# A change to a kernel

A Trainium2 kernel in raw Bass for eight cores. Each change is traced through the code before it is run; then its result is given, and at the end why.

## The inputs

From the reference program:

~~~python
kernel_name = 'mk_macaron_d1_jaxref_4096_70c49c'
~~~

The reference program's inputs, by name, type and shape, before any split over the cores:

~~~text
L0_attn_x: float32 [2, 4096, 4096]
L0_attn_Wq: float32 [4096, 4096]
L0_attn_Wk: float32 [128, 4096]
L0_attn_Wv: float32 [128, 4096]
L0_attn_Wo: float32 [4096, 4096]
L0_ffn_W_base: float32 [4096, 4096]
L0_ffn_b_base: float32 [4096]
L0_ffn_W_router: float32 [8, 4096]
L0_ffn_A: float32 [8, 16, 4096]
L0_ffn_B: float32 [8, 4096, 16]
~~~

## The kernel

This version passes the check below. Parts that the changes do not touch are left out, as marked.

~~~python
import numpy as np
import concourse.bass as bass
import concourse.mybir as mybir
from concourse.bass_utils import run_bass_kernel_spmd
from contextlib import ExitStack
F32 = mybir.dt.float32
BF16 = mybir.dt.bfloat16
AX = mybir.AxisListType
ALU = mybir.AluOpType
ACT = mybir.ActivationFunctionType
D = 4096
NC = 32
H = 32
DH = 128
OWN = 1024
EXT = 1536
NKC = EXT // 128
SCALE = 1.0 / float(np.sqrt(128.0))
EPS = 1e-5
AW = 56784
def resh(ap, shape):
    names = [chr(97 + i) for i in range(len(shape))]
    return ap.rearrange("p (" + " ".join(names) + ") -> p " + " ".join(names),
                        **{n: s for n, s in zip(names, shape)})
class Region:
    def __init__(self, t, off, words):
        self.t, self.off, self.end = t, off, off + words
    def f32(self, words, shape=None):
        o = self.off
        self.off += words
        assert self.off <= self.end, (self.off, self.end)
        ap = self.t[:, o:o + words]
        return resh(ap, shape) if shape else ap
    def bf16(self, n, shape=None):
        ap = self.f32((n + 1) // 2).bitcast(BF16)
        return resh(ap, shape) if shape else ap
    def sub(self, words):
        o = self.off
        self.off += words
        assert self.off <= self.end, (self.off, self.end)
        return Region(self.t, o, words)
    def again(self):
        return Region(self.t, self.off, self.end - self.off)
def program(T):
    nc = bass.Bass("TRN2", target_bir_lowering=False, dynamic_dma_scratch_size=2048)
    dt = lambda n, s, d=F32, k="ExternalInput": nc.dram_tensor(n, s, d, kind=k).ap()
# ... lines 47 to 66 left out
    E = ctx.enter_context
    arena = E(nc.sbuf_tensor("arena", [128, AW], F32))
    PS = E(nc.psum_tensor("PS", [128, 4096], F32))
    bank = lambda b: PS[:, b * 512:(b + 1) * 512]
    bankh = lambda b: PS[:, b * 512:(b + 1) * 512].bitcast(BF16)
    tk = lambda t: slice(t * 512, (t + 1) * 512)
    root = Region(arena, 0, AW)
    cst = root.sub(1488)
    XCR = [root.sub(8192) for _ in range(3)]
    OR = root.sub(16384)
    WR = [root.sub(2048) for _ in range(3)]
    SGR = root.sub(4096)
    KVR = root.sub(4096)
    xc = [r.again().bf16(NC * 512, (NC, 512)) for r in XCR]
# ... lines 81 to 112 left out
    ring4 = [ring_r.again().f32(4096)[:, k * 1024:(k + 1) * 1024] for k in range(4)]
# ... lines 114 to 118 left out
    f1 = dict(ar=f_ar, acc1=accr.f32(1536), acc2=accr.f32(1536))
# ... lines 120 to 133 left out
    OT = OR.again().bf16(2 * H * 512, (2, H, 512))
    x1r = XCR[1].again()
    f2 = dict(ar=x1r.bf16(NC * 136, (NC, 136)), bb=x1r.bf16(D),
              xs=[x1r.f32(512) for _ in range(4)], tmp=[x1r.f32(512) for _ in range(2)],
              hw=x1r.bf16(OWN))
    kv2 = KVR.again()
    f2.update(acc1=kv2.f32(1024), acc2=kv2.f32(1024), sqs=[kv2.f32(512) for _ in range(2)],
              rh=kv2.f32(1024))
    FF = {"f1": f1, "wo": f2, "f2": f2}
# ... lines 143 to 160 left out
    x2s = [up0[:, 4096 + k * 1024:4096 + (k + 1) * 1024] for k in range(4)]
    x2s += [x2v[:, k * 1024:(k + 1) * 1024] for k in range(8)]
    upo = OR.again().f32(8192)
    x2s += [upo[:, k * 1024:(k + 1) * 1024] for k in range(8)]
    xc3 = [xc[0], xc[2]]
    NAMES = ["eye", "cst", "setup", "cast", "rcopy", "pcopy", "hwcopy", "acczero",
             "moments", "sqrt", "normed", "turned", "mturn", "dmul", "hwt", "evac", "acc",
             "mlow", "mrcol", "mhwt", "mk", "mout", "mstat",
             "sq", "meanback", "varback", "ln", "rs1", "tables", "kvhalf", "krope", "vmul", "vdone",
             "mkv", "mvt", "c1v", "c1p", "mq", "rope", "qshift", "qmul", "qadd", "msc", "sig", "mav", "comb", "mtr", "ocopy",
             "c2v", "c2p"]
    NAMES += ["stg%d" % k for k in range(2)] + ["xa%d" % k for k in range(6)] + ["xb%d" % k for k in range(6)]
    NAMES += ["xs%d" % k for k in range(4)] + ["st%d" % k for k in range(4)]
    NAMES += ["rg%d" % k for k in range(8)] + ["ry%d" % k for k in range(20)] + ["cs%d" % k for k in range(2)]
    S = {n: E(nc.semaphore("s_" + n)) for n in NAMES}
    C = {n: 0 for n in NAMES}
    def up(name, key, by=1):
        C[name] += by
        T[name, key] = C[name]
        return S[name], by
    def at(name, key):
        return S[name], T.get((name, key), 1)
    TK, TV, TQ, TO, TF = 32, 33, 34, 66, 98
# ... lines 184 to 188 left out
    HALF = {key: m for m, key in enumerate(halves) if key is not None}
# ... lines 190 to 207 left out
    def half_dst(key):
        k, hf = key
        ch = slice(hf * 16, (hf + 1) * 16)
        if k == "wa":
            return f1["ar"][:, ch, 0:128]
        if k == "wa2":
            return f2["ar"][:, ch, 0:128]
        if k == "bs":
            return resh(f1["bb"], (NC, 128))[:, ch, :]
        if k == "bs2":
            return resh(f2["bb"], (NC, 128))[:, ch, :]
        return wring[k % 3][:, ch, :]
# ... lines 220 to 227 left out
    EV = [("f1",) + p for p in order1] + [("wo",) + p for p in ordero] + [("f2",) + p for p in order2]
    EN = {key: n for n, key in enumerate(EV)}
    MM = [("f1",) + p for p in order1] + [("wo",) + p for p in ordero] + [("f2",) + p for p in prods2]
    MN = {key: n for n, key in enumerate(MM)}
    def bank_of(key):
        base = {"f1": 0, "wo": 96, "f2": 96}[key[0]]
        return (MN[key] - base) % 4
    def before_in_bank(key):
        n = MN[key] - 4
        return MM[n] if n >= 0 and (key[0] != "wo" or n >= 96) else None
    tile_last = {}
    for of in range(32):
        tile_last[of] = ("mk", ("f1", of, 2 if of < 29 else 1))
        tile_last[TO + of] = ("mout", ("wo", of, 1))
        tile_last[TF + of] = ("mk", ("f2", of, 1))
    tile_last[TK] = ("mkv", (1, 0))
    tile_last[TV] = ("mkv", (1, 1))
    for h in range(H):
        tile_last[TQ + h] = ("mq", 2 * h + 1)
    xslot = [4, 5, 1, 2, 0, 1, 2, 0, 1, 2, 0, 3]
    def xhalf(i, n):
        return last_x[n] if i == 11 else xbuf[xslot[i]][:, n * 2048:(n + 1) * 2048]
    x1_seq = [(t, c) for t in (2, 0, 1) for c in range(0, NC, 2)]
    x1_slot = [n % 8 if n < 32 else n % 4 for n in range(48)]
# ... lines 252 to 254 left out
        while nx < 48 and nx - (8 if nx < 36 else 4) <= n:
            x1_after[n].append(nx)
            nx += 1
    x1_of = {}
    for n, (t, c) in enumerate(x1_seq):
        x1_of[(t, c)] = x1_of[(t, c + 1)] = n
    c1 = lambda n: "c1p" if n % 4 == 3 else "c1v"
    MB = {2: (6, 4), 0: (7, 5), 1: (6, 4)}
    x2_seq = [(t, c) for t in range(2) for c in range(0, NC, 2)]
    x2_slot = [n if n < 12 else 12 + (n - 12) % 8 for n in range(32)]
    x2_after, nx = [], 20
    for n in range(32):
        x2_after.append([])
        while nx < 32 and nx - 8 <= n:
            x2_after[n].append(nx)
            nx += 1
    x2_of = {}
    for n, (t, c) in enumerate(x2_seq):
        x2_of[(t, c)] = x2_of[(t, c + 1)] = n
    c2 = lambda n: "c2p" if n % 4 == 3 else "c2v"
    MB2 = {0: (6, 4), 1: (7, 5)}
    NU = 2 * H
    SC_AT = [19, 21, 23, 25, 27, 29]
    SB = [(2,), (3,), (4,), (5,), (0, 1), (6, 7)]
    AV_AT = {14: 0, 16: 1}
    kv_bank = {2: (0, 1), 0: (2, 3), 1: (4, 5)}
    def ext_slot(e):
        return 8 + e if e < 2 else (e - 2 if e < 10 else e)
    def s_col(j, p):
        if 2 <= j <= 5:
            return (j - 2) * 512 + p * 128
        if j < 2:
            return 2048 + j * 256 + p * 128
        return 2560 + (j - 6) * 256 + (p - 2) * 128
    def sc_bank(u, k):
        return 2 + (6 * u + k) % 3
    def sync(sy):
        def half(*key):
            m = HALF[key]
            if m == 11:
                sy.wait_ge(*at("normed", 11))
            elif m >= 2:
                sy.wait_ge(*at("cast", m - 2))
            sy.dma_start(out=stg[m % 2], in_=half_src(key)).then_inc(*up("stg%d" % (m % 2), m, 16))
        def tile(k):
            half(k, 0)
            half(k, 1)
        def landed(*key):
            m = HALF[key]
            sy.wait_ge(*at("stg%d" % (m % 2), m))
        def piece(i):
            k = xslot[i]
            earlier = [j for j in range(i) if xslot[j] == k]
            if earlier:
                sy.wait_ge(*at("normed", earlier[-1]))
            if i == 11:
                sy.wait_ge(*at("cast", HALF[("wa", 1)]))
            sy.dma_start(out=xhalf(i, 0), in_=xp_h[i][:, 0:2048]).then_inc(*up("xa%d" % k, i, 16))
            sy.dma_start(out=xhalf(i, 1), in_=xp_h[i][:, 2048:4096]).then_inc(*up("xb%d" % k, i, 16))
        def come(i):
            sy.wait_ge(*at("xb%d" % xslot[i], i))
        def residual(n):
# ... lines 317 to 320 left out
            if stage == "wo" and n - 96 < 4:
                sy.wait_ge(*at("mq", NU - 1))
            elif n >= 4:
                sy.wait_ge(*at("st%d" % k, n - 4))
# ... lines 325 to 333 left out
            sy.dma_start(out=FF[stage]["xs"][k], in_=src[t, of]).then_inc(*up("xs%d" % k, n, 16))
        def x1_load(n):
            t, c = x1_seq[n]
            k = x1_slot[n]
            earlier = [j for j in range(n) if x1_slot[j] == k]
            if earlier:
                sy.wait_ge(*at(c1(earlier[-1]), earlier[-1]))
            for of in (c, c + 1):
                m = EN["f1", of, t]
                sy.wait_ge(*at("st%d" % (m % 4), m))
            if n < 8:
                sy.wait_ge(*at("hwcopy", ("f1", 2)))
                sy.wait_ge(*at("mturn", (10, 3)))
                sy.wait_ge(*at("normed", 11))
            sy.dma_start(out=resh(ring4[k], (2, 512)), in_=x1h[t, c:c + 2].rearrange("c p n -> p c n")
                         ).then_inc(*up("rg%d" % k, n, 16))
        def x1_loads_behind(first, count):
            for n in range(first, first + count):
                for m in x1_after[n]:
                    x1_load(m)
# ... lines 354 to 405 left out
        def residual1(n):
            if n < 96:
                residual(n)
# ... lines 409 to 423 left out
        x1_loads_behind(26, 3)
        def table(t, j, earlier):
            sy.wait_ge(*at("mk", ("f1", 31, 1)))
            if earlier is not None:
                sy.wait_ge(*at("tables", (earlier, 1)))
            sy.dma_start(out=csr[2 * j], in_=cos_h[t]).then_inc(*up("cs%d" % j, (t, 0), 16))
            sy.dma_start(out=csr[2 * j + 1], in_=sin_h[t]).then_inc(*up("cs%d" % j, (t, 1), 16))
# ... lines 431 to 443 left out
        for n in range(96, 101):
            residual(n)
        def x2_load(n):
            t, c = x2_seq[n]
            k = x2_slot[n]
            if n >= 20:
                sy.wait_ge(*at(c2(n - 8), n - 8))
            for of in (c, c + 1):
                m = EN["wo", of, t]
                sy.wait_ge(*at("st%d" % (m % 4), m))
            if n < 12:
                sy.wait_ge(*at("mtr", NU - 1))
                sy.wait_ge(*at("ocopy", NU - 1))
                sy.wait_ge(*at("comb", (NU - 1, 3)))
                sy.wait_ge(*at("qadd", NU - 1))
                sy.wait_ge(*at("mq", NU - 1))
            else:
                sy.wait_ge(*at("mout", ("wo", 31, 0)))
            sy.dma_start(out=resh(x2s[k], (2, 512)), in_=x2h[t, c:c + 2].rearrange("c p n -> p c n")
                         ).then_inc(*up("ry%d" % k, n, 16))
        def x2_loads_behind(first, count):
            for n in range(first, first + count):
                for m in x2_after[n]:
                    x2_load(m)
        def residualo(n):
            if n < 160:
                residual(n)
# ... lines 471 to 529 left out
    def gpsimd(q):
# ... lines 531 to 535 left out
        def store(stage, of, t, sums=True):
            n = EN[stage, of, t]
            f = FF[stage]
            xs = f["xs"][n % 4]
            dst = {"f1": x1h, "wo": x2h, "f2": out_h}[stage]
            q.wait_ge(*at("evac", n))
            q.dma_start(out=dst[t, of], in_=xs).then_inc(*up("st%d" % (n % 4), n, 16))
            if sums:
                a1 = f["acc1"][:, tk(t)]
                a2 = f["acc2"][:, tk(t)]
                if (stage, t) in last_sum:
                    q.wait_ge(*at("acc", ("a2", last_sum[stage, t])))
                q.tensor_tensor(a1, a1, xs, ALU.add).then_inc(*up("acc", ("a1", n)))
                q.wait_ge(*at("sq", n))
                q.tensor_tensor(a2, a2, f["sqs"][n % 2], ALU.add).then_inc(*up("acc", ("a2", n)))
                last_sum[stage, t] = n
        for of, t in order1[:87]:
            store("f1", of, t)
        def center1(first, count):
            for n in range(first, first + count):
                if n % 4 == 3:
                    t, c = x1_seq[n]
                    q.wait_ge(*at("rg%d" % x1_slot[n], n))
                    q.wait_ge(*at("meanback", ("f1", t)))
                    q.wait_ge(*at("mk", ("f1", 31, t)))
                    q.tensor_tensor(xc[t][:, c:c + 2, :], resh(ring4[x1_slot[n]], (2, 512)),
                                    f1["acc1"][:, tk(t)].unsqueeze(1).broadcast_to([128, 2, 512]),
                                    ALU.subtract).then_inc(*up("c1p", n))
        store("f1", 29, 2, False)
        store("f1", 30, 2, False)
        store("f1", 31, 2, False)
        center1(0, 2)
        store("f1", 29, 0, False)
        center1(2, 5)
        store("f1", 30, 0, False)
        center1(7, 5)
        store("f1", 31, 0, False)
        center1(12, 4)
        store("f1", 29, 1, False)
        center1(16, 5)
        store("f1", 30, 1, False)
        center1(21, 5)
        store("f1", 31, 1, False)
        center1(26, 22)
        for u in range(NU):
            q.wait_ge(*at("qshift", u))
            if u == 0:
                q.wait_ge(*at("tables", (1, 1)))
            q.tensor_tensor(rt2[u % 2], rt2[u % 2], tab[u % 2][1], ALU.mult).then_inc(*up("qmul", u))
            q.wait_ge(*at("qmul", u))
            q.wait_ge(*at("rope", u))
            if u >= 2:
                q.wait_ge(*at("sig", (u - 2, 5)))
            q.tensor_tensor(qrb[u % 2], rt1[u % 2], rt2[u % 2], ALU.add).then_inc(*up("qadd", u))
        q.wait_ge(*at("acczero", "wo"))
        q.drain()
        store("wo", 0, 0)
        store("wo", 0, 1)
        for of in range(1, 29):
            for t in range(2):
                store("wo", of, t)
        def center2(first, count):
            for n in range(first, first + count):
                if n % 4 == 3:
                    t, c = x2_seq[n]
                    q.wait_ge(*at("ry%d" % x2_slot[n], n))
                    q.wait_ge(*at("meanback", ("wo", t)))
                    if n >= 8:
                        q.wait_ge(*at("c2v", 2))
                        q.wait_ge(*at("c2p", 3))
                    if n >= 16:
                        q.wait_ge(*at("c2v", 10))
                        q.wait_ge(*at("c2p", 11))
                    q.tensor_tensor(xc3[t][:, c:c + 2, :], resh(x2s[x2_slot[n]], (2, 512)),
                                    f2["acc1"][:, tk(t)].unsqueeze(1).broadcast_to([128, 2, 512]),
                                    ALU.subtract).then_inc(*up("c2p", n))
        store("wo", 29, 0, False)
        store("wo", 30, 0, False)
        store("wo", 31, 0, False)
        center2(0, 3)
        store("wo", 29, 1, False)
        center2(3, 5)
        store("wo", 30, 1, False)
        center2(8, 5)
        store("wo", 31, 1, False)
        center2(13, 19)
        for of, t in order2:
            store("f2", of, t, False)
        for n in range(220, 224):
            q.wait_ge(*at("st%d" % (n % 4), n))
    def scalar(a):
        def cast(*key, parts=1, behind=None):
# ... lines 628 to 639 left out
        def tile(k, parts=1):
            cast(k, 0, parts=parts)
            cast(k, 1, parts=parts)
        def deviation(i):
            a.wait_ge(*at("moments", i))
            a.activation(std[i % 2], meanvar[i % 2][:, 1:2], ACT.Sqrt, bias=eps4, scale=4.0).then_inc(*up("sqrt", i))
        def turned(i):
            t, p = i // 4, i % 4
            for g in range(4):
                a.wait_ge(*at("mturn", (i, g)))
                a.activation(xc[t][:, 8 * g:8 * g + 8, p * 128:(p + 1) * 128],
                             resh(bankh(6 + g % 2)[:, 0:1024], (8, 128)), ACT.Copy).then_inc(*up("turned", (i, g)))
        def gate(stage, t):
            if stage == "f2":
                a.wait_ge(*at("mrcol", t))
                if t > 0:
                    a.wait_ge(*at("hwt", (stage, t - 1)))
                a.activation(rcol, bank(6)[:, 0:4], ACT.Copy).then_inc(*up("rcopy", t))
            a.wait_ge(*at("dmul", (stage, t)))
            a.activation(p1, dm, ACT.Sigmoid, scale=2.0)
            a.activation(p2, dm, ACT.Sigmoid, scale=-2.0).then_inc(*up("pcopy", (stage, t)))
        def hwcopy(stage, t):
            a.wait_ge(*at("mhwt", (stage, t)))
            a.activation(FF[stage]["hw"][:, tk(t)], bankh(4)[:, 0:512], ACT.Copy).then_inc(*up("hwcopy", (stage, t)))
        def sq(stage, of, t):
            n = EN[stage, of, t]
            f = FF[stage]
            a.wait_ge(*at("evac", n))
            if stage == "wo" and n - 96 < 2:
                a.wait_ge(*at("acczero", "wo"))
            elif n >= 2:
                a.wait_ge(*at("acc", ("a2", n - 2)))
            a.activation(f["sqs"][n % 2], f["xs"][n % 4], ACT.Square).then_inc(*up("sq", n))
        def late(stage, of, t):
            n = EN[stage, of, t]
            f = FF[stage]
            s = f["sqs"][n % 2].bitcast(BF16)
            a.wait_ge(*at("evac", n))
            ps, po, pt = EV[n - 2]
            if po < 29:
                a.wait_ge(*at("acc", ("a2", n - 2)))
            else:
                a.wait_ge(*at("mstat", (ps, pt, po - 29)))
            a.activation(s[:, 0:512], f["xs"][n % 4], ACT.Copy)
            a.activation(s[:, 512:1024], f["xs"][n % 4], ACT.Square).then_inc(*up("sq", n))
        def stat(stage, t, mb):
            f = FF[stage]
            a.wait_ge(*at("mstat", (stage, t, 2)))
            a.activation(f["acc1"][:, tk(t)], bank(mb), ACT.Copy)
            a.activation(f["acc2"][:, tk(t)], bank(mb), ACT.Square).then_inc(*up("meanback", (stage, t)))
        a.dma_start(out=eyef, in_=eye_h).then_inc(*up("eye", 0, 16))
        a.dma_start(out=bh, in_=bb_h).then_inc(*up("cst", 1, 16))
# ... lines 692 to 766 left out
        def rs1(t):
            a2 = f1["acc2"][:, tk(t)]
            a.wait_ge(*at("varback", ("f1", t)))
            a.activation(a2, a2, ACT.Ln, bias=eps1, scale=1.0).then_inc(*up("ln", ("f1", t)))
            a.wait_ge(*at("ln", ("f1", t)))
            a.activation(a2, a2, ACT.Exp, scale=-0.5).then_inc(*up("rs1", t))
# ... lines 773 to 777 left out
        def ocopy(u):
            a.wait_ge(*at("mtr", u))
            if u == 0:
                a.wait_ge(*at("vdone", 1))
                for of, t in ((31, 0), (31, 2), (31, 1), (30, 1), (29, 1)):
                    n = EN["f1", of, t]
                    a.wait_ge(*at("st%d" % (n % 4), n))
                a.wait_ge(*at("c1p", 47))
            a.activation(OT[:, u % 2, u // 2, :], bankh(7)[:, 0:512], ACT.Copy).then_inc(*up("ocopy", u))
        def sigmoid(u, k):
            a.wait_ge(*at("msc", (u, k)))
            if u >= 2:
                a.wait_ge(*at("mav", (u - 2, 3)))
            a.activation(sgb[u % 2][:, k * 512:(k + 1) * 512], bank(sc_bank(u, k)), ACT.Sigmoid,
                         scale=SCALE).then_inc(*up("sig", (u, k)))
        def qshift(u):
            a.wait_ge(*at("rope", u))
            if u >= 2:
                a.wait_ge(*at("qadd", u - 2))
            a.activation(rt2[u % 2][0:64], bank(u % 2)[64:128], ACT.Copy)
            a.activation(rt2[u % 2][64:128], bank(u % 2)[0:64], ACT.Copy).then_inc(*up("qshift", u))
        for u in range(NU):
            qshift(u)
# ... lines 801 to 812 left out
        for of in range(1, 29):
            if of > 1:
                tile(TO + of + 2)
            if of == 4:
                a.wait_ge(*at("mq", NU - 1))
                a.activation(f2["ar"][:, :, 128:136], resh(rst, (NC, 8)), ACT.Copy)
            for t in range(2):
# ... lines 820 to 838 left out
        def rs2(t):
            rh = f2["rh"][:, tk(t)]
            a.wait_ge(*at("varback", ("wo", t)))
            a.activation(rh, f2["acc2"][:, tk(t)], ACT.Ln, bias=eps4, scale=4.0).then_inc(*up("ln", ("wo", t)))
            a.wait_ge(*at("ln", ("wo", t)))
            a.activation(rh, rh, ACT.Exp, scale=-0.5).then_inc(*up("rs1", ("wo", t)))
# ... lines 845 to 858 left out
    def vector(v):
# ... lines 860 to 864 left out
        def moments(i):
            j, k = i % 2, xslot[i]
            for g in range(8):
                if g == 0:
                    v.wait_ge(*at("xa%d" % k, i))
                if g == 4:
                    v.wait_ge(*at("xb%d" % k, i))
                v.bn_stats(stats[j][:, g, :], xhalf(i, g // 4)[:, (g % 4) * 512:(g % 4 + 1) * 512])
            v.drain()
            v.bn_aggr(meanvar[j], stats[j]).then_inc(*up("moments", i))
# ... lines 875 to 910 left out
        def gated(stage, t):
# ... lines 912 to 918 left out
            if (stage, t) != ("f1", 0):
                v.wait_ge(*at("mhwt", (stage, t - 1) if t > 0 else ("f1", 2)))
            for p in range(3):
                v.tensor_tensor(h4[:, p], resh(arv[:, p, 0:128], (8, 16)),
# ... lines 923 to 926 left out
        def evac(stage, of, t):
            key = (stage, of, t)
            n = EN[key]
            f = FF[stage]
            xs = f["xs"][n % 4]
            b = bank(bank_of(key))
            v.wait_ge(*at("mout", key))
            v.wait_ge(*at("xs%d" % (n % 4), n))
            if stage == "wo":
                v.tensor_tensor(xs, b, xs, ALU.add).then_inc(*up("evac", n))
            elif stage == "f1":
                v.scalar_tensor_tensor(xs, b, bh[:, of:of + 1], xs, ALU.add, ALU.add).then_inc(*up("evac", n))
            else:
                if of == 0:
                    v.wait_ge(*at("rs1", ("wo", t)))
                v.tensor_tensor(b, b, f["rh"][:, tk(t)], ALU.mult)
                v.drain()
                v.scalar_tensor_tensor(xs, b, bh[:, of:of + 1], xs, ALU.add, ALU.add).then_inc(*up("evac", n))
        def varback(stage, t, sb):
            a2 = FF[stage]["acc2"][:, tk(t)]
            v.wait_ge(*at("meanback", (stage, t)))
            v.tensor_tensor(a2, bank(sb), a2, ALU.subtract).then_inc(*up("varback", (stage, t)))
        moments(0)
        v.wait_ge(*at("eye", 0))
# ... lines 951 to 977 left out
            evac("f1", of, t)
        for of in range(3, 29):
            for t in range(3):
                evac("f1", of, t)
        def center1(first, count):
            for n in range(first, first + count):
                if n % 4 != 3:
                    t, c = x1_seq[n]
                    v.wait_ge(*at("rg%d" % x1_slot[n], n))
                    if n % 16 == 0:
                        v.wait_ge(*at("meanback", ("f1", t)))
                        v.wait_ge(*at("mk", ("f1", 31, t)))
                    v.tensor_tensor(xc[t][:, c:c + 2, :], resh(ring4[x1_slot[n]], (2, 512)),
                                    bank(MB[t][0]).unsqueeze(1).broadcast_to([128, 2, 512]),
                                    ALU.subtract).then_inc(*up("c1v", n))
        evac("f1", 29, 2)
        evac("f1", 30, 2)
        evac("f1", 31, 2)
        varback("f1", 2, 4)
        center1(0, 2)
        evac("f1", 29, 0)
# ... lines 999 to 1009 left out
        def tables(t, j):
            a2 = f1["acc2"][:, tk(t)]
            v.wait_ge(*at("cs%d" % j, (t, 1)))
            v.wait_ge(*at("rs1", t))
            v.tensor_tensor(tab[t][0], csr[2 * j], a2, ALU.mult)
            v.tensor_tensor(tab[t][1], csr[2 * j + 1], a2, ALU.mult).then_inc(*up("tables", (t, 1)))
            v.drain()
        def rotate(src, tb, r1, r2):
            v.tensor_tensor(r1, src, tb[0], ALU.mult)
            v.tensor_tensor(r2[0:64], src[64:128], tb[1][0:64], ALU.mult)
            return v.tensor_tensor(r2[64:128], src[0:64], tb[1][64:128], ALU.mult)
        def keys(t):
            v.wait_ge(*at("mkv", (t, 0)))
            if t == 2:
                v.wait_ge(*at("c1v", 30))
                v.wait_ge(*at("c1p", 31))
            rotate(bank(kv_bank[t][0]), tab[t], f1["tmp"][0], f1["tmp"][1]).then_inc(*up("kvhalf", (t, 0)))
            v.drain()
            v.tensor_tensor(krb[:, tk(t)], f1["tmp"][0], f1["tmp"][1], ALU.add).then_inc(*up("krope", t))
        def values(t):
            j = t % 2
            v.wait_ge(*at("mkv", (t, 1)))
            if t == 2:
                v.wait_ge(*at("mstat", ("f1", 1, 2)))
            if t == 0:
                v.wait_ge(*at("mvt", 2))
            v.tensor_tensor(vTb[j], bank(kv_bank[t][1]), f1["acc2"][:, tk(t)],
                            ALU.mult).then_inc(*up("vmul", t))
        def values_back(t):
            sl = slice(t * 4, t * 4 + 4)
            v.wait_ge(*at("mvt", t))
            v.tensor_tensor(vext[:, sl, 0:128], resh(bankh(7)[:, 0:512], (4, 128)),
                            vmb[:, sl].unsqueeze(2).broadcast_to([128, 4, 128]), ALU.mult)
            v.tensor_copy(vext[:, sl, 128:129], vmb[:, sl].unsqueeze(2)).then_inc(*up("vdone", t))
        center1(26, 3)
        varback("f1", 1, 4)
# ... lines 1046 to 1062 left out
        values_back(1)
        def rope(u):
            j = u % 2
            v.wait_ge(*at("mq", u))
            if u >= 2:
                v.wait_ge(*at("qadd", u - 2))
            v.tensor_tensor(rt1[j], bank(j), tab[j][0], ALU.mult).then_inc(*up("rope", u))
        def combine(u, p):
            sm = usm[p // 2]
            s0 = bank(5)[:, 128:129]
            win = bass.AP(s0.tensor, s0.offset, [s0.ap[0], (512, 2), (130, 2), (130, 2)])
            Q = (u % 2) * 4 + p
            v.wait_ge(*at("mav", (u, p + 1)))
            v.reduce_sum(resh(sm[:, 0:4], (2, 2)), win, axis=AX.X)
            v.drain()
# ... lines 1078 to 1090 left out
            if u >= 2 and p == 0:
                v.wait_ge(*at("mtr", u - 2))
            for i in range(2):
                v.scalar_tensor_tensor(obf[(u % 2) * 4 + p + i], bank(5 + i)[:, 260:388],
                                       sm[:, 9 + 2 * i:10 + 2 * i], utm[2 * i + 1],
                                       ALU.mult, ALU.add).then_inc(*up("comb", (u, p + i)))
        for u in range(NU + 2):
            if u < NU:
# ... lines 1099 to 1101 left out
            if 1 <= u <= NU:
                combine(u - 1, 0)
        v.wait_ge(*at("mav", (NU - 1, 3)))
        v.memset(f2["acc1"], 0.0)
        v.memset(f2["acc2"], 0.0).then_inc(*up("acczero", "wo"))
        for of, t in ordero[:58]:
            evac("wo", of, t)
        def center2(first, count):
            for n in range(first, first + count):
                if n % 4 != 3:
                    t, c = x2_seq[n]
                    v.wait_ge(*at("ry%d" % x2_slot[n], n))
                    if n % 16 == 0:
                        v.wait_ge(*at("meanback", ("wo", t)))
                    if n == 8:
                        v.wait_ge(*at("c2p", 3))
                    if n == 16:
                        v.wait_ge(*at("c2p", 11))
                    v.tensor_tensor(xc3[t][:, c:c + 2, :], resh(x2s[x2_slot[n]], (2, 512)),
                                    bank(MB2[t][0]).unsqueeze(1).broadcast_to([128, 2, 512]),
                                    ALU.subtract).then_inc(*up("c2v", n))
        evac("wo", 29, 0)
        evac("wo", 30, 0)
        evac("wo", 31, 0)
        varback("wo", 0, 4)
        center2(0, 3)
        evac("wo", 29, 1)
# ... lines 1129 to 1145 left out
    def tensor(t_):
        pe = t_
        def weights(k, c):
            if c == 0:
                pe.wait_ge(*at("cast", HALF[(k, 0)]))
            if c == 16:
                pe.wait_ge(*at("cast", HALF[(k, 1)]))
# ... lines 1153 to 1191 left out
        def rcolumn(t):
            rh = f2["rh"][:, tk(t)]
            pe.wait_ge(*at("rs1", ("wo", t)))
            if t == 1:
                pe.wait_ge(*at("rcopy", 0))
            for p in range(3):
                pe.matmul(bank(6)[:, p:p + 1], rh[0:1, p * 128:(p + 1) * 128], one1[0:1, 0:1], start=True, stop=True)
            pe.matmul(bank(6)[:, 3:4], rh[0:1, 384:512], one1[0:1, 0:1], start=True,
                      stop=True).then_inc(*up("mrcol", t))
        def gtrans(stage, t):
            pe.wait_ge(*at("hwt", (stage, t)))
            for p in range(3):
                pe.transpose(bankh(4)[:, p * 128:(p + 1) * 128], hwt[:, p * 128:(p + 1) * 128], idb)
            pe.transpose(bankh(4)[:, 384:512], hwt[:, 384:512], idb).then_inc(*up("mhwt", (stage, t)))
        def products(key, xct, k, between=None, stop=False, last=True):
            w = wring[k % 3]
            b = bank(bank_of(key))
            prior = before_in_bank(key)
            if prior is not None:
                pe.wait_ge(*at("evac", EN[prior]))
            for c in range(NC):
                weights(k, c)
                mm = pe.matmul(b, w[:, c, :], xct[:, c, :], start=(c == 0), stop=(stop and c == NC - 1))
                if c == NC - 1:
                    mm.then_inc(*up("mout" if stop else "mk", key))
                if between is not None:
                    between(c)
        def bias(key):
            stage, of, t = key
            f = FF[stage]
            if of < 3:
                pe.wait_ge(*at("hwcopy", (stage, t)))
            pe.matmul(bank(bank_of(key)), f["bb"][:, of * 128:(of + 1) * 128], f["hw"][:, tk(t)], start=False,
                      stop=True).then_inc(*up("mout", key))
        def stat(stage, t, n, mb, sb):
            f = FF[stage]
            if n == 0:
                last = EN[stage, 28, t]
                pe.wait_ge(*at("acc", ("a2", last)))
                pe.matmul(bank(mb), onesf, f["acc1"][:, tk(t)], start=True, stop=False)
                pe.matmul(bank(sb), onesf, f["acc2"][:, tk(t)], start=True, stop=False)
            m = EN[stage, 29 + n, t]
            s = f["sqs"][m % 2].bitcast(BF16)
            pe.wait_ge(*at("sq", m))
            pe.matmul(bank(mb), onesb, s[:, 0:512], start=False, stop=(n == 2))
            pe.matmul(bank(sb), onesb, s[:, 512:1024], start=False,
                      stop=(n == 2)).then_inc(*up("mstat", (stage, t, n)))
        def lowranks(t, behind=None):
            for p in range(4):
                lowrank("f1", xc[t], t, p)
                if behind is not None:
                    turn(behind[p], 2 * (p % 2))
                    turn(behind[p], 2 * (p % 2) + 1)
        def turns(i, places):
            def between(c):
                if c in places:
                    turn(i, places.index(c))
            return between
        def group0(of, t, between=None):
            products(("f1", of, t), xc[t], of, between)
# ... lines 1252 to 1266 left out
        def biases(c):
            if c == 7:
                pe.wait_ge(*at("cast", HALF[("bs", 0)]))
                bias(("f1", 0, 0))
                bias(("f1", 1, 0))
# ... lines 1272 to 1290 left out
        def stat1(t, n):
            def between(c):
                if c == 18:
                    if n == 0 and t == 2:
                        pe.wait_ge(*at("turned", (11, 3)))
                        pe.wait_ge(*at("hwcopy", ("f1", 2)))
                        pe.wait_ge(*at("hwt", ("f1", 2)))
                    stat("f1", t, n, *MB[t])
            return between
        def stat11(c):
            if c == 18:
                pe.wait_ge(*at("c1v", 14))
                pe.wait_ge(*at("varback", ("f1", 2)))
                stat("f1", 1, 0, *MB[1])
        def group1(of, t, between=None):
            products(("f1", of, t), xc[t], of, between)
            bias(("f1", of, t))
        group1(29, 2)
# ... lines 1309 to 1316 left out
        def keyval(t, which, between=None):
# ... lines 1318 to 1327 left out
                pe.wait_ge(*at("evac", EN["f1", 31, 1]))
            if (t, which) == (1, 0):
                pe.wait_ge(*at("varback", ("f1", 1)))
            for c in range(NC):
                if c % 2 == 0:
                    n = x1_of[(t, c)]
                    pe.wait_ge(*at(c1(n), n))
                weights(k, c)
                mm = pe.matmul(bank(b), w[:, c, :], xc[t][:, c, :], start=(c == 0), stop=(c == NC - 1))
                if c == NC - 1:
                    mm.then_inc(*up("mkv", (t, which)))
                if between is not None:
                    between(c)
        def vtrans(t):
            pe.wait_ge(*at("vmul", t))
            if t == 2:
                pe.wait_ge(*at("c1v", 30))
                pe.wait_ge(*at("c1p", 31))
            if t == 0:
                pe.wait_ge(*at("vdone", 2))
            if t == 1:
                pe.wait_ge(*at("vdone", 0))
            for p in range(3):
                pe.transpose(bankh(7)[:, p * 128:(p + 1) * 128], vTb[t % 2][:, p * 128:(p + 1) * 128], idb)
            pe.transpose(bankh(7)[:, 384:512], vTb[t % 2][:, 384:512], idb).then_inc(*up("mvt", t))
        def stat12(c):
            if c == 10:
                stat("f1", 1, 1, *MB[1])
            if c == 18:
                stat("f1", 1, 2, *MB[1])
# ... lines 1358 to 1362 left out
        def queries(u, between=None):
            h, hf = u // 2, u % 2
            w = wring[(TQ + h) % 3]
            if u >= 2:
                pe.wait_ge(*at("rope", u - 2))
                pe.wait_ge(*at("qshift", u - 2))
            else:
                pe.wait_ge(*at(*(("kvhalf", (2, 0)) if u == 0 else ("vmul", 2))))
            for c in range(NC):
                if h == 0 and c % 2 == 0:
                    n = x1_of[(hf, c)]
                    pe.wait_ge(*at(c1(n), n))
                weights(TQ + h, c)
                mm = pe.matmul(bank(u % 2), w[:, c, :], xc[hf][:, c, :], start=(c == 0), stop=(c == NC - 1))
                if c == NC - 1:
                    mm.then_inc(*up("mq", u))
                if between is not None:
                    between(c)
        def score(u, k):
# ... lines 1382 to 1384 left out
            if k == 0:
                pe.wait_ge(*at("qadd", u))
            if u == 0 and k < 3:
                pe.wait_ge(*at("vdone", 1))
            else:
                pe.wait_ge(*at("sig", (u, k - 3) if k >= 3 else (u - 1, k + 3)))
            for i, j in enumerate(js):
                s = ext_slot(4 * (u % 2) + j)
# ... lines 1393 to 1395 left out
                if i == len(js) - 1:
                    mm.then_inc(*up("msc", (u, k)))
        def weigh(u, p):
            b = bank(5 + p % 2)
            if p == 0:
                pe.wait_ge(*at("sig", (u, 5)))
            if p >= 2:
                pe.wait_ge(*at("comb", (u, p - 2)))
            elif u > 0:
                pe.wait_ge(*at("comb", (u - 1, p + 2)))
            for i in range(6):
                j = 2 * (p // 2) + i
                o = s_col(j, p)
                mm = pe.matmul(b[:, (i // 2) * 130:(i // 2) * 130 + 130], sgb[u % 2][:, o:o + 128],
                               vext[:, ext_slot(4 * (u % 2) + j), :], start=(i % 2 == 0), stop=(i % 2 == 1))
            mm.then_inc(*up("mav", (u, p)))
        def otrans(u):
            pe.wait_ge(*at("comb", (u, 3)))
            if u > 0:
                pe.wait_ge(*at("ocopy", u - 1))
            for p in range(3):
                pe.transpose(bankh(7)[:, p * 128:(p + 1) * 128], obf[(u % 2) * 4 + p], idb)
            pe.transpose(bankh(7)[:, 384:512], obf[(u % 2) * 4 + 3], idb).then_inc(*up("mtr", u))
        def attend(u):
            def between(c):
                if u >= 1 and c in AV_AT:
                    weigh(u - 1, AV_AT[c])
                if u >= 2 and c == 17:
                    otrans(u - 2)
                if u < NU and c in SC_AT:
                    score(u, SC_AT.index(c))
                if u >= 1 and c == 31:
                    weigh(u - 1, 2)
                    weigh(u - 1, 3)
            return between
# ... lines 1431 to 1435 left out
        for u in range(NU - 1):
            queries(u + 1, attend(u))
        def first(t, u, between):
            pe.wait_ge(*at("ocopy", u - 3))
            pe.wait_ge(*at("rope", u - 2 if t == 1 else u - 1))
            pe.wait_ge(*at("qshift", u - 2 if t == 1 else u - 1))
            w = wring[TO % 3]
            for c in range(NC):
                if c < 31:
                    weights(TO, c)
                    pe.matmul(bank(t), w[:, c, :], OT[:, t, c, :], start=(c == 0), stop=False)
                between(c)
        def last_head(t):
            pe.wait_ge(*at("ocopy", NU - 2 + t))
            pe.matmul(bank(t), wring[TO % 3][:, 31, :], OT[:, t, 31, :], start=False,
                      stop=True).then_inc(*up("mout", ("wo", 0, t)))
# ... lines 1452 to 1455 left out
        def stat2(t, n):
            def between(c):
                if c == 18:
                    if n == 0 and t == 0:
                        pe.wait_ge(*at("sig", (NU - 1, 5)))
                        pe.wait_ge(*at("comb", (NU - 1, 3)))
                    stat("wo", t, n, *MB2[t])
            return between
        for of in range(1, 29):
            for t in range(2):
                if of == 1:
                    pe.wait_ge(*at("sig", (NU - 1, 3 + t)))
                products(("wo", of, t), OT[:, t], TO + of, stop=True)
                if of == 1 and t == 0:
# ... lines 1470 to 1476 left out
        def centred(t, between=None):
            def run(c):
                if between is not None:
                    between(c)
                if c % 2 == 1 and c < 31:
                    n = x2_of[(t, c + 1)]
                    pe.wait_ge(*at(c2(n), n))
            pe.wait_ge(*at(c2(16 * t), 16 * t))
            return run
        def group2(of, t, between=None):
            products(("f2", of, t), xc3[t], TF + of, between)
        group2(0, 0, centred(0, stat2(1, 2)))
        for p in range(4):
            lowrank("f2", xc3[0], 0, p)
# ... lines 1491 to 1519 left out
def build():
    T = {}
    program(T)[1].close()
    known = dict(T)
    made = program(T)
    assert known == T
    return made
def _rope_tables(pos):
    inv = 1.0 / (10000.0 ** (np.arange(0, DH, 2, dtype=np.float32) / np.float32(DH)))
    f = np.outer(pos.astype(np.float32), inv)
    cos = np.zeros((len(pos), DH), dtype=np.float32)
    sin = np.zeros((len(pos), DH), dtype=np.float32)
    cos[:, 0::2] = np.cos(f); cos[:, 1::2] = np.cos(f)
    sin[:, 0::2] = np.sin(f); sin[:, 1::2] = np.sin(f)
    return cos, sin
def _tiles(w):
    o, i = w.shape
    return np.ascontiguousarray(
        w.reshape(o // 128, 128, i // 128, 128).transpose(0, 3, 2, 1)).reshape(o // 128, 128, i)
def kernel(L0_attn_x, L0_attn_Wq, L0_attn_Wk, L0_attn_Wv, L0_attn_Wo,
           L0_ffn_W_base, L0_ffn_b_base, L0_ffn_W_router, L0_ffn_A, L0_ffn_B):
    x = np.asarray(L0_attn_x, np.float32)
    B, S, _ = x.shape
# ... lines 1543 to 1547 left out
        wo=_tiles(f(L0_attn_Wo)),
# ... lines 1549 to 1602 left out
~~~

## The check

Each version is built for the chip and then run in the instruction-level simulator with its race detector on. The run must end, and the outputs must be finite and agree with the reference within bounds. A version can fail by a data race, a semaphore race, a deadlock, NaN or inf, wrong values, a read of memory that it has not written, or a refusal by the build. The simulator fills memory that was never written with NaN and refuses most reads of bytes that still belong to an earlier tile.

## Change 1, to the kernel above

~~~diff
--- before.py
+++ after.py
@@ -167,8 +167,8 @@
              "moments", "sqrt", "normed", "turned", "mturn", "dmul", "hwt", "evac", "acc",
              "mlow", "mrcol", "mhwt", "mk", "mout", "mstat",
              "sq", "meanback", "varback", "ln", "rs1", "tables", "kvhalf", "krope", "vmul", "vdone",
-             "mkv", "mvt", "c1v", "c1p", "mq", "rope", "qshift", "qmul", "qadd", "msc", "sig", "mav", "comb", "mtr", "ocopy",
-             "c2v", "c2p"]
+             "mkv", "mvt", "c1v", "mq", "rope", "qshift", "qmul", "qadd", "msc", "sig", "mav", "comb", "mtr", "ocopy",
+             "c2v"]
     NAMES += ["stg%d" % k for k in range(2)] + ["xa%d" % k for k in range(6)] + ["xb%d" % k for k in range(6)]
     NAMES += ["xs%d" % k for k in range(4)] + ["st%d" % k for k in range(4)]
     NAMES += ["rg%d" % k for k in range(8)] + ["ry%d" % k for k in range(20)] + ["cs%d" % k for k in range(2)]
@@ -258,7 +258,6 @@
     x1_of = {}
     for n, (t, c) in enumerate(x1_seq):
         x1_of[(t, c)] = x1_of[(t, c + 1)] = n
-    c1 = lambda n: "c1p" if n % 4 == 3 else "c1v"
     MB = {2: (6, 4), 0: (7, 5), 1: (6, 4)}
     x2_seq = [(t, c) for t in range(2) for c in range(0, NC, 2)]
     x2_slot = [n if n < 12 else 12 + (n - 12) % 8 for n in range(32)]
@@ -271,7 +270,6 @@
     x2_of = {}
     for n, (t, c) in enumerate(x2_seq):
         x2_of[(t, c)] = x2_of[(t, c + 1)] = n
-    c2 = lambda n: "c2p" if n % 4 == 3 else "c2v"
     MB2 = {0: (6, 4), 1: (7, 5)}
     NU = 2 * H
     SC_AT = [19, 21, 23, 25, 27, 29]
@@ -337,7 +335,7 @@
             k = x1_slot[n]
             earlier = [j for j in range(n) if x1_slot[j] == k]
             if earlier:
-                sy.wait_ge(*at(c1(earlier[-1]), earlier[-1]))
+                sy.wait_ge(*at("c1v", earlier[-1]))
             for of in (c, c + 1):
                 m = EN["f1", of, t]
                 sy.wait_ge(*at("st%d" % (m % 4), m))
@@ -447,7 +445,7 @@
             t, c = x2_seq[n]
             k = x2_slot[n]
             if n >= 20:
-                sy.wait_ge(*at(c2(n - 8), n - 8))
+                sy.wait_ge(*at("c2v", n - 8))
             for of in (c, c + 1):
                 m = EN["wo", of, t]
                 sy.wait_ge(*at("st%d" % (m % 4), m))
@@ -551,32 +549,15 @@
                 last_sum[stage, t] = n
         for of, t in order1[:87]:
             store("f1", of, t)
-        def center1(first, count):
-            for n in range(first, first + count):
-                if n % 4 == 3:
-                    t, c = x1_seq[n]
-                    q.wait_ge(*at("rg%d" % x1_slot[n], n))
-                    q.wait_ge(*at("meanback", ("f1", t)))
-                    q.wait_ge(*at("mk", ("f1", 31, t)))
-                    q.tensor_tensor(xc[t][:, c:c + 2, :], resh(ring4[x1_slot[n]], (2, 512)),
-                                    f1["acc1"][:, tk(t)].unsqueeze(1).broadcast_to([128, 2, 512]),
-                                    ALU.subtract).then_inc(*up("c1p", n))
         store("f1", 29, 2, False)
         store("f1", 30, 2, False)
         store("f1", 31, 2, False)
-        center1(0, 2)
         store("f1", 29, 0, False)
-        center1(2, 5)
         store("f1", 30, 0, False)
-        center1(7, 5)
         store("f1", 31, 0, False)
-        center1(12, 4)
         store("f1", 29, 1, False)
-        center1(16, 5)
         store("f1", 30, 1, False)
-        center1(21, 5)
         store("f1", 31, 1, False)
-        center1(26, 22)
         for u in range(NU):
             q.wait_ge(*at("qshift", u))
             if u == 0:
@@ -594,31 +575,12 @@
         for of in range(1, 29):
             for t in range(2):
                 store("wo", of, t)
-        def center2(first, count):
-            for n in range(first, first + count):
-                if n % 4 == 3:
-                    t, c = x2_seq[n]
-                    q.wait_ge(*at("ry%d" % x2_slot[n], n))
-                    q.wait_ge(*at("meanback", ("wo", t)))
-                    if n >= 8:
-                        q.wait_ge(*at("c2v", 2))
-                        q.wait_ge(*at("c2p", 3))
-                    if n >= 16:
-                        q.wait_ge(*at("c2v", 10))
-                        q.wait_ge(*at("c2p", 11))
-                    q.tensor_tensor(xc3[t][:, c:c + 2, :], resh(x2s[x2_slot[n]], (2, 512)),
-                                    f2["acc1"][:, tk(t)].unsqueeze(1).broadcast_to([128, 2, 512]),
-                                    ALU.subtract).then_inc(*up("c2p", n))
         store("wo", 29, 0, False)
         store("wo", 30, 0, False)
         store("wo", 31, 0, False)
-        center2(0, 3)
         store("wo", 29, 1, False)
-        center2(3, 5)
         store("wo", 30, 1, False)
-        center2(8, 5)
         store("wo", 31, 1, False)
-        center2(13, 19)
         for of, t in order2:
             store("f2", of, t, False)
         for n in range(220, 224):
@@ -782,7 +744,7 @@
                 for of, t in ((31, 0), (31, 2), (31, 1), (30, 1), (29, 1)):
                     n = EN["f1", of, t]
                     a.wait_ge(*at("st%d" % (n % 4), n))
-                a.wait_ge(*at("c1p", 47))
+                a.wait_ge(*at("c1v", 47))
             a.activation(OT[:, u % 2, u // 2, :], bankh(7)[:, 0:512], ACT.Copy).then_inc(*up("ocopy", u))
         def sigmoid(u, k):
             a.wait_ge(*at("msc", (u, k)))
@@ -981,15 +943,14 @@
                 evac("f1", of, t)
         def center1(first, count):
             for n in range(first, first + count):
-                if n % 4 != 3:
-                    t, c = x1_seq[n]
-                    v.wait_ge(*at("rg%d" % x1_slot[n], n))
-                    if n % 16 == 0:
-                        v.wait_ge(*at("meanback", ("f1", t)))
-                        v.wait_ge(*at("mk", ("f1", 31, t)))
-                    v.tensor_tensor(xc[t][:, c:c + 2, :], resh(ring4[x1_slot[n]], (2, 512)),
-                                    bank(MB[t][0]).unsqueeze(1).broadcast_to([128, 2, 512]),
-                                    ALU.subtract).then_inc(*up("c1v", n))
+                t, c = x1_seq[n]
+                v.wait_ge(*at("rg%d" % x1_slot[n], n))
+                if n % 16 == 0:
+                    v.wait_ge(*at("meanback", ("f1", t)))
+                    v.wait_ge(*at("mk", ("f1", 31, t)))
+                v.tensor_tensor(xc[t][:, c:c + 2, :], resh(ring4[x1_slot[n]], (2, 512)),
+                                bank(MB[t][0]).unsqueeze(1).broadcast_to([128, 2, 512]),
+                                ALU.subtract).then_inc(*up("c1v", n))
         evac("f1", 29, 2)
         evac("f1", 30, 2)
         evac("f1", 31, 2)
@@ -1022,7 +983,7 @@
             v.wait_ge(*at("mkv", (t, 0)))
             if t == 2:
                 v.wait_ge(*at("c1v", 30))
-                v.wait_ge(*at("c1p", 31))
+                v.wait_ge(*at("c1v", 31))
             rotate(bank(kv_bank[t][0]), tab[t], f1["tmp"][0], f1["tmp"][1]).then_inc(*up("kvhalf", (t, 0)))
             v.drain()
             v.tensor_tensor(krb[:, tk(t)], f1["tmp"][0], f1["tmp"][1], ALU.add).then_inc(*up("krope", t))
@@ -1108,18 +1069,17 @@
             evac("wo", of, t)
         def center2(first, count):
             for n in range(first, first + count):
-                if n % 4 != 3:
-                    t, c = x2_seq[n]
-                    v.wait_ge(*at("ry%d" % x2_slot[n], n))
-                    if n % 16 == 0:
-                        v.wait_ge(*at("meanback", ("wo", t)))
-                    if n == 8:
-                        v.wait_ge(*at("c2p", 3))
-                    if n == 16:
-                        v.wait_ge(*at("c2p", 11))
-                    v.tensor_tensor(xc3[t][:, c:c + 2, :], resh(x2s[x2_slot[n]], (2, 512)),
-                                    bank(MB2[t][0]).unsqueeze(1).broadcast_to([128, 2, 512]),
-                                    ALU.subtract).then_inc(*up("c2v", n))
+                t, c = x2_seq[n]
+                v.wait_ge(*at("ry%d" % x2_slot[n], n))
+                if n % 16 == 0:
+                    v.wait_ge(*at("meanback", ("wo", t)))
+                if n == 8:
+                    v.wait_ge(*at("c2v", 3))
+                if n == 16:
+                    v.wait_ge(*at("c2v", 11))
+                v.tensor_tensor(xc3[t][:, c:c + 2, :], resh(x2s[x2_slot[n]], (2, 512)),
+                                bank(MB2[t][0]).unsqueeze(1).broadcast_to([128, 2, 512]),
+                                ALU.subtract).then_inc(*up("c2v", n))
         evac("wo", 29, 0)
         evac("wo", 30, 0)
         evac("wo", 31, 0)
@@ -1299,7 +1259,7 @@
             return between
         def stat11(c):
             if c == 18:
-                pe.wait_ge(*at("c1v", 14))
+                pe.wait_ge(*at("c1v", 15))
                 pe.wait_ge(*at("varback", ("f1", 2)))
                 stat("f1", 1, 0, *MB[1])
         def group1(of, t, between=None):
@@ -1331,7 +1291,7 @@
             for c in range(NC):
                 if c % 2 == 0:
                     n = x1_of[(t, c)]
-                    pe.wait_ge(*at(c1(n), n))
+                    pe.wait_ge(*at("c1v", n))
                 weights(k, c)
                 mm = pe.matmul(bank(b), w[:, c, :], xc[t][:, c, :], start=(c == 0), stop=(c == NC - 1))
                 if c == NC - 1:
@@ -1342,7 +1302,7 @@
             pe.wait_ge(*at("vmul", t))
             if t == 2:
                 pe.wait_ge(*at("c1v", 30))
-                pe.wait_ge(*at("c1p", 31))
+                pe.wait_ge(*at("c1v", 31))
             if t == 0:
                 pe.wait_ge(*at("vdone", 2))
             if t == 1:
@@ -1371,7 +1331,7 @@
             for c in range(NC):
                 if h == 0 and c % 2 == 0:
                     n = x1_of[(hf, c)]
-                    pe.wait_ge(*at(c1(n), n))
+                    pe.wait_ge(*at("c1v", n))
                 weights(TQ + h, c)
                 mm = pe.matmul(bank(u % 2), w[:, c, :], xc[hf][:, c, :], start=(c == 0), stop=(c == NC - 1))
                 if c == NC - 1:
@@ -1480,8 +1440,8 @@
                     between(c)
                 if c % 2 == 1 and c < 31:
                     n = x2_of[(t, c + 1)]
-                    pe.wait_ge(*at(c2(n), n))
-            pe.wait_ge(*at(c2(16 * t), 16 * t))
+                    pe.wait_ge(*at("c2v", n))
+            pe.wait_ge(*at("c2v", 16 * t))
             return run
         def group2(of, t, between=None):
             products(("f2", of, t), xc3[t], TF + of, between)
~~~

### Trace

1. The diff, hunk by hunk.
   - `NAMES`: semaphores `c1p` and `c2p` go.
   - Lambdas `c1` and `c2` go.
   - `x1_load`, `x2_load`: slot-reuse waits use `c1v`/`c2v`.
   - gpsimd: `center1`, `center2` and their calls go; stores stay.
   - `ocopy`: `c1p 47` becomes `c1v 47`.
   - vector `center1`, `center2`: the `n % 4 != 3` filter goes, so 48 and 32 trips all run there, with the mean from PSUM.
   - `keys(2)`, `vtrans(2)`: `c1p 31` becomes `c1v 31`.
   - `stat11`: `c1v 14` becomes `c1v 15`.
   - `keyval`, `queries`, `centred`: waits by `c1v`/`c2v`.

2. Names and counts. `up` records the running count per key, and `build` runs `program` twice, so forward references resolve. `c1v` now has one increment per n, from one engine: n=0 gives 1, n=15 gives 16, n=47 gives 48. `c2v` runs 1 to 32. Every printed use of `c1p`, `c2p`, `c1(` and `c2(` is replaced. Whether a left-out line still uses one cannot be seen; the diff is taken as complete.

3. Values. Pool subtracted `f1["acc1"]`, which `stat` on ScalarE fills by `ACT.Copy` from `bank(mb)`. VectorE subtracts `bank(MB[t][0])`, the same numbers in fp32. For n=3: t=2, c=6, slot 3, bank 6. One PSUM input and one SBUF input go to an SBUF output, which the Trainium skill's PSUM page allows (at most one tensor input from PSUM). This is the same form that n=0,1,2 already used.

4. Waits that left with the Pool blocks: `rg`, `meanback`, `mk ("f1",31,t)`, `ry`, `c2v 2`, `c2p 3`, `c2v 10`, `c2p 11`. Does n=3 on VectorE still have them? `rg` is waited on for each n. `meanback` and `mk` are waited on at n=0, 16, 32, ahead of 3, 19, 35 in the same queue, and the queue is strict FIFO. They are covered.

5. Ring slots in part one. The load of n=11 into slot 3 waits `c1v` for n=3 (value 4); n=35 has slot 3, earlier user 27; n=47 has slot 3, earlier user 43. Each wait names the actual reader, so no overwrite can precede the read.

6. Could the mean bank be rewritten while the new last trip reads it?
   - Bank 6, t=2: n=15 is now the last reader. The next statistics group there is `stat("f1", 1, 0, *MB[1])`, behind `c1v 15`. The old value 14 would have been one short, and the diff raises it.
   - Bank 7, t=0: n=31 is last. `vtrans(2)` writes bank 7 and waits `c1v 31`.
   - Bank 6, t=1: n=47 is last. `weigh(0, 1)` is the next visible writer, issued in `attend(1)` during `queries(2)`. `queries(1)` has by then waited up to `x1_of[(1,30)]`=47. `attend(0)` issues only scores, in banks 2 to 4.
   - Bank 6 in part two: n=15 is last. `centred(0)` at c=29 waits for `x2_of[(0,30)]`=15 inside `group2(0, 0, ...)`, and `lowrank("f2", ...)` is issued after that. Where `rcolumn` is called is left out; its `rs1` wait and the gate place it with the later work.
   - Bank 7, t=1: `centred(1)`, whose call is left out, would cover n=31 likewise.

7. In-place hazards of `center2`. Slots 0 to 3 sit at words 4096 onward of `up0`. If `up0` is the first xc region (its definition is left out), n=8 with c=16 writes words 4096 to 4607, where slot 0 holds n=0. The `n == 8` wait is now `c2v 3` (value 4), covering n=0..3. The `n == 16` wait is `c2v 11` (value 12), covering n=4..11 in slots 4 to 11. Both replace the former VectorE plus Pool pairs. Slots 12 to 19: load 20 waits `c2v 12`, load 31 waits `c2v 23`.

8. Self-waits: can VectorE wait for a centring it has not issued? `c2v 3` is met by `center2(3, 5)`, before n=8; `c2v 11` belongs to an earlier trip than n=16. `keys(2)` waits `c1v 31`. The old code already waited there for `c1v 30`, so 30 was issued earlier on VectorE. The visible chunk is `center1(26, 3)`, ending at 28, and the next chunk's size is left out. A chunk reaching 30 but stopping short of 31 would hang; the half boundary at n=31 makes 29..31 the natural chunk. This stays a small residual doubt.

9. Cycles with PE. `stat11` needs `c1v 15`: its statistics also need `sq` of (29,1), hence `evac("f1", 29, 1)`. On Pool the removed `center1(12, 4)` stood before `store("f1", 29, 1, False)`; the VectorE chunks on printed lines follow the same cadence (`center1(0, 2)`, then `evac("f1", 29, 0)`). Loading n=15 needs `c1v 7` and stores of t=2, neither of which waits on `stat11`.
   Part two: `stat2(1, 2)` sits at c=18 of `group2(0, 0)`. Before it, c=17 waits for `x2_of[(0,18)]`=9. VectorE reaches 9 in its counterpart of `center2(8, 5)`, ahead of `evac("wo", 31, 1)`, whose products PE already issued. No cycle appears.

10. Cycles with the sync queue. `x1_loads_behind(26, 3)` issues loads 34 and 35, waiting for n=26 and 27; VectorE does `center1(26, 3)`. The chunks match, multiples-of-four-less-one included. Later chunks are left out.

11. Pool after removal. Its next work is `qmul(0)`, behind `qshift(0)`, which follows `rope(0)` on VectorE, and behind `tables`; `qadd` waits on `rope` too. The old Pool reads of `ring4` and `acc1` no longer exist, so fewer readers need guarding. `ocopy(0)` overwrites the O region after `vdone 1` and `c1v 47`, the last ring read. `store` keeps its own `evac` waits. That closes on `a.wait_ge(*at("c1v", 47))`.

12. Weighing. The move takes work from Pool to VectorE and renames every visible wait to the engine now doing it. The riskiest new access is VectorE's read of bank 6 for n=15 against the first write of `stat("f1", 1, 0, ...)`, closed by `pe.wait_ge(*at("c1v", 15))`. The remaining doubt is the unseen chunk before `keys(2)`, where a shortfall would deadlock. The forecast is a pass, slower than before.

Verdict before the run: it passes the check (chance of passing: 90 in 100).

### Result

The version passed the check. It also gave the right result on a Trainium2 chip.

## Why change 1 passed

A near version failed with a data race:

~~~text
PsumBankConflict: PSUM bank conflict (core 0): PE WRITE(PS) and the earlier DVE READ(PS) both use PSUM bank 6, partitions 0-31, and nothing orders them: the earlier instruction is DVE instruction #293 and engine PE is only synchronized with DVE instructions through #292.
Prior Instruction I-6805 : DVE TensorTensor out=[dt.bfloat16@arena_set+51104:[[113568, 128], [1, 1024]]] in=[dt.float32@arena_set+55760:[[56784, 128], [1, 1024]], dt.float32@PS_set+3072:[[4096, 128], [0, 2], [1, 512]]] op=AluOpType.subtract  update:S[s_c1v]++1
[cut]
~~~

From that version to this one:

~~~diff
--- before.py
+++ after.py
@@ -1260,5 +1260,5 @@
         def stat11(c):
             if c == 18:
-                pe.wait_ge(*at("c1v", 14))
+                pe.wait_ge(*at("c1v", 15))
                 pe.wait_ge(*at("varback", ("f1", 2)))
                 stat("f1", 1, 0, *MB[1])
~~~

The place that the near version breaks is PSUM bank 6. For t=2 the mean stands there (`MB = {2: (6, 4), 0: (7, 5), 1: (6, 4)}`), and the change makes VectorE read it for n=15 too, a trip that Pool used to do from `f1["acc1"]`. The next writer shown is `stat("f1", 1, 0, *MB[1])` on the PE, also into bank 6. `pe.wait_ge(*at("c1v", 15))` in `stat11` keeps it behind that last read.

The near version differs only there: it waits for `c1v` of n=14. With one increment per n, that is value 15, while the read of n=15 brings 16. Its message fits: PE writes bank 6, the earlier DVE read is a subtract that increments `s_c1v`, its input at offset 3072 is 6 × 512, and PE is synchronized only through #292, one short of #293. The message does not print n, but its output address gives it: `xc[2]` starts at word 1488 + 2 × 8192 = 17872, and 51104 = 2 × 17872 + 30 × 512 in bf16 elements, which is c=30 of t=2, so n=15. The rule comes from the message: two engines on one PSUM bank and the same partitions must be ordered. The PSUM page of the Trainium skill describes the same collision on the chip.

In the kernel before the change the wait for 14 sufficed, because `if n % 4 != 3` kept n=15 off VectorE.

The trace in hindsight. The forecast was right. Step 6 decided it: it named n=15 as the new last reader of bank 6 and the old wait as one short, which the near run confirms. One reason in step 6 is false: the `rs1` wait and the gate do not place `rcolumn` after the bank-6 reads of part two. On the printed lines, `rs1` for ("wo", 0) is shown behind `varback("wo", 0, 4)` alone, which VectorE issues before `center2(0, 3)`, and the gate waits for `mrcol`, so it comes after `rcolumn` has written. The printed lines would order it only if its call, which is left out, stands behind the `c2v` waits of `centred(0)` in the PE queue. Steps 2, 6, 7, 8, 9 and 10 leaned in part on left-out lines: the unseen uses of removed names, the places of `rcolumn` and `centred(1)`, the definition of `up0`, and the later chunk sizes. The pass settles that the build meets no removed name and that, in the simulator, the run before `keys(2)` reaches n=31 without a hang.

To carry over. When work moves to another engine, find the new last reader of each PSUM bank on that engine and check that the bank's next writer waits for that trip's count, not for the old last one.
